# A change to a kernel

A Trainium2 kernel in raw Bass. Each change is traced through the code before it is run; then its result is given, and at the end why.

## The inputs

From the reference program:

~~~python
kernel_name = 'mk_adaln_d1_jaxref_r8_675754'
_drawn_inputs = setup_inputs
def setup_inputs(seed: int=0):
    np.random.seed(seed)
    _w = jnp.asarray
    def _L0_attn_setup():
        import jax, jax.numpy as jnp
        import numpy as np
        B, S, H_DIM = (2, 256, 256)
        N_HEADS, D_HEAD = (16, 128)
        key = jax.random.key(seed)
        k1, k2, k3 = jax.random.split(key, 3)
        x = jax.random.normal(k1, (B, S, H_DIM), dtype=jnp.float32)
        w_qkv = jax.random.normal(k2, (H_DIM, 3 * N_HEADS * D_HEAD), dtype=jnp.float32) * 0.02
        w_o = jax.random.normal(k3, (N_HEADS * D_HEAD, H_DIM), dtype=jnp.float32) * 0.02
        return {'x': x, 'w_qkv': w_qkv, 'w_o': w_o}
    _L0_attn_in = _L0_attn_setup()
    def _L0_ffn_setup():
        import jax, jax.numpy as jnp
        import numpy as np
        DIM = 256
        HID = 704
        ZERO_POINT = 128.0
        def _qlinear(x, wq, scale):
            W = (wq.astype(jnp.float32) - ZERO_POINT) * scale[:, None]
            return jnp.einsum('bsd,hd->bsh', x, W)
        key = jax.random.key(seed)
        ks = jax.random.split(key, 7)
        B, S = (4, 256)
        sg = jax.random.uniform(ks[1], (HID,)) * (0.02 / np.sqrt(DIM)) + 0.0001
        su = jax.random.uniform(ks[3], (HID,)) * (0.02 / np.sqrt(DIM)) + 0.0001
        sd = jax.random.uniform(ks[5], (DIM,)) * (0.02 / np.sqrt(HID)) + 0.0001
        return {'x': jax.random.normal(ks[0], (B, S, DIM), dtype=jnp.float32), 'wq_gate': jax.random.randint(ks[2], (HID, DIM), 0, 32, dtype=jnp.int32), 's_gate': sg, 'wq_up': jax.random.randint(ks[4], (HID, DIM), 0, 32, dtype=jnp.int32), 's_up': su, 'wq_down': jax.random.randint(ks[6], (DIM, HID), 0, 32, dtype=jnp.int32), 's_down': sd}
    _L0_ffn_in = _L0_ffn_setup()
    _L0_c = _w((lambda *s: np.random.randn(*s).astype(np.float32) * 0.05)(2, 256))
    _L0_wmod = _w((lambda *s: np.random.randn(*s).astype(np.float32) * 0.05)(256, 6 * 256) * 256 ** (-0.5))
    _d = {'L0_attn_x': _L0_attn_in['x'], 'L0_attn_w_qkv': _L0_attn_in['w_qkv'], 'L0_attn_w_o': _L0_attn_in['w_o'], 'L0_ffn_wq_gate': _L0_ffn_in['wq_gate'], 'L0_ffn_s_gate': _L0_ffn_in['s_gate'], 'L0_ffn_wq_up': _L0_ffn_in['wq_up'], 'L0_ffn_s_up': _L0_ffn_in['s_up'], 'L0_ffn_wq_down': _L0_ffn_in['wq_down'], 'L0_ffn_s_down': _L0_ffn_in['s_down'], 'L0_c': _L0_c, 'L0_wmod': _L0_wmod}
    _x0 = _d['L0_attn_x']
    _d['L0_attn_x'] = jax.random.normal(jax.random.fold_in(jax.random.key(seed), 1), (2, 1024, 256), dtype=_x0.dtype)
    del _x0
    return _d
def setup_inputs(seed=0):
    import zlib
    import numpy as np
    out = dict(_drawn_inputs(seed))
    spreads = {}
    factors = {'L0_ffn_s_gate': 8.0, 'L0_ffn_s_up': 8.0, 'L0_ffn_s_down': 8.0}
    for name, (base, spread) in spreads.items():
        noise = np.random.default_rng([zlib.crc32(name.encode()), seed]).standard_normal(out[name].shape)
        drawn = base * np.exp(spread * noise) if base else spread * noise
        out[name] = jnp.asarray(drawn.astype(out[name].dtype))
    for name, factor in factors.items():
        out[name] = (out[name] * factor).astype(out[name].dtype)
    return out
~~~

## The kernel

This version passes the check below. Parts that the changes do not touch are left out, as marked.

~~~python
from contextlib import ExitStack
import concourse.bass as bass
from concourse import mybir
F32 = mybir.dt.float32
F32R = mybir.dt.float32r
I32 = mybir.dt.int32
ALU = mybir.AluOpType
ACT = mybir.ActivationFunctionType
AX = mybir.AxisListType
P = 128
BANK = 512
EPS = 1e-5
ZERO_POINT = 128.0
GATE_MIN = 0.25
def adaln_block(nc, x_d, w_qkv_d, w_o_d, wq_gate_d, s_gate_d, wq_up_d, s_up_d, wq_down_d, s_down_d,
                c_d, wmod_d, out_d):
    B, S, D = x_d.shape
    DH = 128
    NH = w_o_d.shape[0] // DH
    HID = wq_gate_d.shape[0]
    SCALE = float(DH) ** -0.5
    DC = D // P
    QT = S // P
    NT = B * QT
    PAIRS = NH // 2
    UNITS = 2 * B
    STEPS = UNITS * QT
    HF = HID // P
    HR = HID - HF * P
    HK = HF + 1
    GU = 2 * HF + 1
    TB = BANK // P
# ... lines 33 to 71 stand in the diff
            return ctx.enter_context(nc.sbuf_tensor(name, shape, dt))
        def pb(name, shape):
            return ctx.enter_context(nc.psum_tensor(name, shape, F32))
        def sem(name):
            return ctx.enter_context(nc.semaphore(name))
# ... lines 77 to 81 left out
        prob = sb("prob", [P, 4, S])
        psumw = sb("psumw", [P, 2, S])
        praw = sb("praw", [P, 2, BANK])
        ysc = sb("ysc", [P, 2, 2 * D])
        wraw = sb("wraw", [P, 3, DC, 2 * DH])
# ... lines 87 to 91 left out
        wvTh = sb("wvTh", [P, 2, DC, P], F32R)
        wvTl = sb("wvTl", [P, 2, DC, P], F32R)
        mvoh = sb("mvoh", [P, DC, 2 * D], F32R)
        mvol = sb("mvol", [P, DC, 2 * D], F32R)
        wguh = sb("wguh", [P, DC, GU * P], F32R)
# ... lines 97 to 100 left out
        ident = sb("ident", [P, P])
        ones = sb("ones", [P, 2])
        gates = sb("gates", [P, 2, B, D])
# ... lines 104 to 111 left out
        rstd = sb("rstd", [P, NT])
        nmax = sb("nmax", [P, 4])
        zsum = sb("zsum", [P, 4])
# ... lines 115 to 128 stand in the diff
        acth = qk[:, 0, 0:3, :].rearrange("p a n -> p (a n)").rearrange("p (k n) -> p k n", k=HK)
        actl = qk[:, 1, 0:3, :].rearrange("p a n -> p (a n)").rearrange("p (k n) -> p k n", k=HK)
        ffnraw = ysc[:, :, :]
        silg = prob[:, 0, :].rearrange("p (a n) -> p a n", a=2)
        act32 = prob[:, 1, :].rearrange("p (a n) -> p a n", a=2)
        score = [pb(f"score{i}", [P, 2, BANK]) for i in range(2)]
        proj = pb("proj", [P, BANK])
        misc = pb("misc", [P, BANK])
# ... lines 137 to 143 stand in the diff
        wmod_in = [sem(f"wmod_in{m}") for m in range(2)] + [sem("wmodg_in")]
        wqkv_in, wo_in = sem("wqkv_in"), sem("wo_in")
        stored = sem("stored")
# ... lines 147 to 152 stand in the diff
        proj_mm, proj_read, proj_hi, first_lo, proj_lo = (sem(n) for n in (
# ... lines 154 to 188 stand in the diff
                return P, n * P, wguh[:, c, s * P:(s + n) * P], wgul[:, c, s * P:(s + n) * P]
            _, k, n, rows = bank
            return (rows, n * D, wdh[0:rows, k:k + n, :].rearrange("p k d -> p (k d)"),
                    wdl[0:rows, k:k + n, :].rearrange("p k d -> p (k d)"))
# ... lines 193 to 198 left out
        def _(sp):
# ... lines 200 to 225 left out
            for n, (w_d, s_d) in enumerate(((wq_gate_d, s_gate_d), (wq_up_d, s_up_d))):
# ... lines 227 to 230 left out
                with nc.allow_non_contiguous_dma(reason="one scale per row"):
                    sp.dma_start(sgu[:, n * HF:(n + 1) * HF],
                                 s_d[0:HF * P].rearrange("(k p) -> p k", p=P)).then_inc(ffnw_in, 16)
                    sp.dma_start(sgu[rem, 2 * HF:GU],
                                 s_d[HF * P:HID].rearrange("(p a) -> p a", a=1)).then_inc(ffnw_in, 16)
# ... lines 236 to 245 stand in the diff
                load_wo(p + 1)
            with sp.Fori(0, PAIRS - 1) as p:
                next_pair(p)
            for t in range(NT):
                sp.wait_ge(out_done, t + 1)
# ... lines 251 to 253 left out
        def _(pool):
# ... lines 255 to 274 left out
            def y_add(n, i, b):
                t = b * QT + i
                pool.wait_ge(y_scaled, n + 1)
                if i == 0:
                    pool.wait_ge(attn_zero, 1)
                for a in range(2):
                    if a:
                        pool.wait_ge(y_added, n * 2 + 1)
# ... lines 283 to 288 stand in the diff
                pool.wait_ge(pool_chain, 2 + t + 1)
                nc.gpsimd.tensor_tensor(x[:, t, :], x[:, t, :], attn[:, t, :], ALU.add).then_inc(resid_done, 1)
            def rstd_block(m, n):
                tiles = slice(n * TB, (n + 1) * TB)
                pool.wait_ge(stats_done, m * NB + n + 1)
                nc.gpsimd.tensor_tensor(rstd[:, tiles], mv[:, tiles, 1], minus_half[:, :], ALU.pow)\
                  .then_inc(rstd_done, 1)
# ... lines 296 to 305 left out
            for c in range(DC):
                nc.gpsimd.tensor_scalar(wdraw[:, c, :], wd_i[:, c, :], -ZERO_POINT, sdn[:, c:c + 1],
                                        ALU.add, ALU.mult).then_inc(ffnw_f, 1)
            def pair(p, first, last):
                for t in range(STEPS):
# ... lines 311 to 318 stand in the diff
                          .then_inc(ffnw_lo, 1)
                    if t == WO_AT:
                        split_wo(p)
# ... lines 322 to 343 stand in the diff
            for n in range(NB * HK):
                k = n % HK
                rows = P if k < HF else HR
# ... lines 347 to 352 left out
        def _(act):
# ... lines 354 to 384 left out
            def hT_blocks(m, n):
                for c in range(DC):
                    hT_block(m, n, c)
# ... lines 388 to 390 left out
                hT_blocks(0, n)
            for g in range(4):
                proj_out(g, 0, g, (proj, misc)[g % 2])
# ... lines 394 to 401 stand in the diff
                for a in range(2):
                    last = nc.scalar.activation(ysc[:, i % 2, a * D:(a + 1) * D],
# ... lines 404 to 420 stand in the diff
                        if k >= 2:
                            act.wait_ge(ffnw_lo, k - 1)
                        nc.scalar.activation(raw, ybank[k % 2][0:rows, 0:cols], ACT.Copy)\
                          .then_inc(ffnw_read, 1)
                        act.wait_ge(ffnw_read, k + 1)
# ... lines 426 to 448 stand in the diff
                    if not (first and t < 4):
                        act.wait_ge(acc_done, p * STEPS + t - 3)
                    nc.scalar.activation(prob[:, t % 4, :], score[t % 2][:, :, :], ACT.Exp,
                                         bias=nmax[:, t % 4:t % 4 + 1], scale=1.0,
                                         accum_out=zsum[:, t % 4:t % 4 + 1]).then_inc(exp_done, 1)
            pair(0, True, False)
            with act.Fori(1, PAIRS - 1) as p:
# ... lines 456 to 472 stand in the diff
                rows = P if k < HF else HR
                act.wait_ge(act_done, n + 1)
# ... lines 475 to 485 left out
        def _(pe):
            def three(out, stat_hi, stat_lo, mov_hi, mov_lo, start, stop):
                nc.tensor.matmul(out, stat_hi, mov_hi, start=start, stop=False)
                nc.tensor.matmul(out, stat_hi, mov_lo, start=False, stop=False)
                return nc.tensor.matmul(out, stat_lo, mov_hi, start=False, stop=stop)
            def modulation(m):
# ... lines 492 to 494 left out
                for n, kind in enumerate((3 * m, 3 * m + 1)):
                    for c2 in range(DC):
                        at = (n * DC + c2) * B
                        for c in range(DC):
                            last = nc.tensor.matmul(misc[:, at:at + B],
# ... lines 500 to 514 stand in the diff
                if m == 1 and n >= 1:
                    pe.wait_ge(act_done, n * HK - 1)
                for c in chunks:
                    for t in range(TB):
                        last = nc.tensor.transpose(xnT_bank(m, n, c)[:, t * P:(t + 1) * P],
                                                   xn_of(m, n)[:, t, c * P:(c + 1) * P], ident[:, :])
                    last.then_inc(xnT_mm, 1)
# ... lines 522 to 561 left out
            def run_y(n, i, m, b, bank=None, after=None):
                c, part = m // 3, m % 3
                if m == 0:
                    signal, count = after or (y_scaled, n + i - 1)
                    if not isinstance(count, int) or count > 0:
                        pe.wait_ge(signal, count)
                st, mov = ((hTh, mvoh), (hTh, mvol), (hTl, mvoh))[part]
                t = b * QT + i
                last = nc.tensor.matmul((ybank[i % 2] if bank is None else bank)[:, :], st[:, c, t * P:(t + 1) * P], mov[:, c, :],
# ... lines 571 to 609 stand in the diff
                        last = nc.tensor.transpose(dst[:, i * P:(i + 1) * P],
                                                   wgu_f[:, s + i, c * P:(c + 1) * P], ident[:, :])
                else:
                    _, k0, n, rows = bank
                    for i in range(n):
                        for c in range(DC):
                            last = nc.tensor.transpose(
                                dst[0:rows, i * D + c * P:i * D + (c + 1) * P],
                                wdraw[:, c, (k0 + i) * P:(k0 + i) * P + rows], ident[:, :])
                last.then_inc(ffnw_mm, 1)
            def pair(p, first, last):
                for t in range(STEPS):
# ... lines 622 to 629 stand in the diff
                        else:
                            pe.wait_ge(proj_lo, p * (4 * UNITS) + 4 * j)
                    if not (first and t < 2):
                        pe.wait_ge(exp_done, p * STEPS + t - 1)
                    run_scores(t, j % 2, t % 2)
                    if not (last and ahead >= UNITS):
                        if ahead >= UNITS and g == half == 0:
                            pe.wait_ge(wqk_lo, p * 2 + 3 + (ahead - UNITS))
# ... lines 638 to 695 stand in the diff
            def run_down(nb):
                if nb:
                    pe.wait_ge(down_free, TB * nb)
                else:
                    pe.wait_ge(y_direct, QT - YP)
                for ks in (range(HF - 1), range(HF - 1, HK)):
                    for t in range(TB):
                        tile = slice(t * P, (t + 1) * P)
                        for k in ks:
                            rows = P if k < HF else HR
                            if t == 0:
                                pe.wait_ge(act_lo, nb * HK + k + 1)
                            last = three(down[t], acth[0:rows, k, tile], actl[0:rows, k, tile],
# ... lines 709 to 719 stand in the diff
        @block.vector
        def _(dve):
            links = [0]
            def link(ins):
                links[0] += 1
                ins.then_inc(dve_chain, 1)
                dve.wait_ge(dve_chain, links[0])
# ... lines 727 to 729 left out
            def statistics(n):
                tiles = range(n * TB, (n + 1) * TB)
                for t in tiles:
                    last = nc.vector.bn_stats(stats[:, t, :], x[:, t, :])
                link(last)
                for t in tiles:
                    last = nc.vector.bn_aggr(mv[:, t, :], stats[:, t, :])
                link(last)
                at = slice(tiles[0], tiles[-1] + 1)
                nc.vector.tensor_scalar_add(mv[:, at, 1], mv[:, at, 1], EPS).then_inc(stats_done, 1)
            def normalise(m, n):
                dve.wait_ge(rstd_done, m * NB + n + 1)
                if m and n or n == 2:
                    dve.wait_ge(xnT_mm, (m * NB + n) * DC)
                for t in range(TB):
                    tt = n * TB + t
                    nc.vector.tensor_scalar(xn_of(m, n)[:, t, :], x[:, tt, :], mv[:, tt, 0:1],
                                            rstd[:, tt:tt + 1], ALU.subtract, ALU.mult).then_inc(xn_done, 1)
# ... lines 748 to 759 left out
            def split_hTs(m, n):
                for c in range(DC):
                    split_hT(m, n, c)
            def first_split(g):
                w, cols = g // 2, slice(g % 2 * BANK, (g % 2 + 1) * BANK)
                dve.wait_ge(proj_hi, g + 1)
                nc.vector.tensor_tensor(qk[:, 0, 2 * w + 1, cols], praw[:, g % 2, :],
# ... lines 767 to 781 stand in the diff
                statistics(n)
            normalise(0, 0)
# ... lines 784 to 802 left out
            def run_acc(p, t):
# ... lines 804 to 807 left out
                else:
                    dve.wait_ge(acc_done, p * STEPS + t)
                    last = nc.vector.scalar_tensor_tensor(psumw[:, par, :], prob[:, buf, :],
                                                          rz[:, buf:buf + 1], psumw[:, par, :],
                                                          ALU.mult, ALU.add)
                last.then_inc(acc_done, 1)
# ... lines 814 to 848 stand in the diff
            with dve.Fori(1, PAIRS - 1) as p:
                pair(p, False, False)
# ... lines 851 to 854 left out
            def residual(t):
                i = t % QT
                if i < YP:
                    dve.wait_ge(y_added, (y_count(PAIRS, 0) + i + 1) * 2)
                else:
# ... lines 860 to 868 stand in the diff
                for a in range(2):
                    last = nc.vector.scalar_tensor_tensor(
                        attn[:, t, :], ylast[i][:, a * D:(a + 1) * D], colsum[:, UNITS - 2 + a, i:i + 1],
                        attn[:, t, :], ALU.mult, ALU.add)
                    if a == 0:
                        link(last)
                last.then_inc(y_direct, 1)
# ... lines 876 to 882 stand in the diff
                nc.vector.tensor_tensor(act32[0:rows, n % 2, :], up[0:rows, :], silg[0:rows, n % 2, :],
                                        ALU.mult).then_inc(act_done, 1)
            def finish(t):
                dve.wait_ge(down_mm, t + 1)
                nc.vector.tensor_tensor(attn[:, t, :], down[t % TB], gates[:, 1, t // QT, :], ALU.mult)\
                  .then_inc(down_free, 1)
# ... lines 889 to 901 stand in the diff
                for k in range(HK):
                    ffn_mult(nb * HK + k)
# ... lines 904 to 935 left out
~~~

## The check

Each version is built for the chip and then run in the instruction-level simulator with its race detector on. The run must end, and the outputs must be finite and agree with the reference within bounds. A version can fail by a data race, a semaphore race, a deadlock, NaN or inf, wrong values, a read of memory that it has not written, or a refusal by the build. The simulator fills memory that was never written with NaN and refuses most reads of bytes that still belong to an earlier tile.

## Change 1, to the kernel above

~~~diff
--- before.py
+++ after.py
@@ -33,39 +33,42 @@
     NB = NT // TB
     assert B == 2 and D == 256 and S == 1024 and NH % 2 == 0 and HR == 64
     UNIT = [(0, 0), (1, 0), (0, 1), (1, 1)]
-    CSTEP = 3
-    T_AT, M0_AT, M1_AT = 5, 12, 14
-    T_EV, M0_EV, M1_EV = 6, 13, 15
-    WO_AT, WQK_AT = 8, (2 * QT + 2, 3 * QT + 2)
+    CSTEP, CEV = 3, (3, 5)
+    T_AT, M0_AT, M1_AT = 6, 13, 14
+    T_EV, M0_EV, M1_EV = 7, 14, 15
+    WO_AT, WQK_AT = 9, (2 * QT + 1, 3 * QT + 1)
     YM = 3 * DC
-    YRANGE = [(0, M0_AT), (M1_EV, STEPS - 1)]
+    YRANGE = [(0, M0_AT - 1), (M1_EV, STEPS - 1)]
     YSUM = [CSTEP, 2 * QT + CSTEP]
-    def y_schedule(phase):
+    def y_schedule(phase, last=False):
         t0, t1 = YRANGE[phase]
-        other = {t: 8 for t in range(CSTEP, STEPS, QT)}
-        other.update({T_AT: 2, M0_AT: 6})
+        other = {t: 2 for t in range(STEPS) if t % QT in (CSTEP, CSTEP + 1) or t == T_AT}
+        if not last:
+            other.update({t: 3 + other.get(t, 0) for t in range(STEPS - QT - 1, STEPS)})
         done = {t0 - 1: 0}
         for t in range(t0, t1 + 1):
-            load = QT * YM - done[t - 1] + sum(other.get(u, 0) for u in range(t, t1 + 1))
-            n = max(0, -(-load // (t1 - t + 1)) - other.get(t, 0))
-            limit = 3 if t == M1_EV else 2 * YM if t <= YSUM[phase] + 1 else QT * YM
-            done[t] = min(done[t - 1] + n, limit) if t < t1 else QT * YM
+            goal, end = (2 * YM, YSUM[phase] + 1) if t <= YSUM[phase] + 1 else (QT * YM, t1)
+            load = goal - done[t - 1] + sum(other.get(u, 0) for u in range(t, end + 1))
+            n = max(0, -(-load // (end - t + 1)) - other.get(t, 0))
+            done[t] = min(done[t - 1] + n, 3 if t == M1_EV else goal) if t < end else goal
         return done
     YDONE = [y_schedule(phase) for phase in range(2)]
-    def y_matmuls(t):
+    YDONE_LAST = [y_schedule(phase, True) for phase in range(2)]
+    def y_matmuls(t, last=False):
         for phase, (t0, t1) in enumerate(YRANGE):
             if t0 <= t <= t1:
-                return phase, range(YDONE[phase][t - 1], YDONE[phase][t])
+                done = (YDONE_LAST if last else YDONE)[phase]
+                return phase, range(done[t - 1], done[t])
         return 0, range(0)
-    def y_scales(t):
+    def y_scales(t, last=False):
         tiles = []
         for phase in range(2):
             for i in range(QT):
-                done = min(u for u, n in YDONE[phase].items() if n >= (i + 1) * YM)
-                if t == max(done + 1, YSUM[phase]):
+                done = min(u for u, n in (YDONE_LAST if last else YDONE)[phase].items() if n >= (i + 1) * YM)
+                if t == max(done + 1, YSUM[phase] + (1 if i == 1 else 0)):
                     tiles.append((phase, i))
         return tiles
-    assert y_scales(STEPS) == [(1, QT - 1)]
+    assert y_scales(STEPS) == y_scales(STEPS, True) == [(1, QT - 1)]
     ctx = ExitStack()
     with ctx:
         def sb(name, shape, dt=F32):
@@ -115,14 +118,14 @@
         rz = sb("rz", [P, 4])
         colsum = sb("colsum", [P, UNITS, QT])
         wmod = prob[:, 0:3, :].rearrange("p a n -> p (a n)").rearrange("p (c n) -> p c n", c=DC)
+        gtmp = wraw[:, 0:2, :, :].rearrange("p w c n -> p (w c n)")
         htmp = [attn[:, NT - TB:NT, :].rearrange("p (a t) d -> p a (t d)", a=2),
-                prob[:, 3, :].rearrange("p (a n) -> p a n", a=2)]
+                gtmp.rearrange("p (a n) -> p a n", a=2)]
         xn_praw, xn_ysc = (m[:, :, :].rearrange("p a n -> p (a n)").rearrange("p (t d) -> p t d", t=TB)
                            for m in (praw, ysc))
         xn_prob = prob[:, 3, :].rearrange("p (t d) -> p t d", t=TB)
         scbc = woraw[:, :, :].rearrange("p a n -> p (a n)").rearrange("p (c b n) -> p c b n", c=DC, b=B)
         wgate = gates[:, :, :, :]
-        gtmp = psumw[:, 1, :].rearrange("p (g b d) -> p g b d", g=2, b=B)
         wgu_f = attn[:, 0:GU, :]
         wgu_i = attn[:, 0:GU, :].bitcast(I32)
         wd_i = wdraw[:, :, :].bitcast(I32)
@@ -137,7 +140,7 @@
         ybank = [pb(f"ybank{i}", [P, BANK]) for i in range(2)]
         four = [score[0][:, 0, :], score[0][:, 1, :], score[1][:, 0, :], score[1][:, 1, :]]
         YP = QT // 2
-        ylast = [ybank[0], proj, ybank[1], four[0], four[1], ybank[0], proj, ybank[1]]
+        ylast = [ybank[0], proj, four[0], four[1], ybank[1], ybank[0], proj, ybank[1]]
         down = [ybank[0][:, 0:D], ybank[1][:, 0:D], proj[:, 0:D], misc[:, 0:D]]
         x_in = [sem(f"x_in{i}") for i in range(NB)]
         c_in, ffnw_in = sem("c_in"), sem("ffnw_in")
@@ -147,6 +150,7 @@
         const_done, pool_chain, dve_chain = sem("const_done"), sem("pool_chain"), sem("dve_chain")
         siluc_done, scbc_done, mod_mm, gate_mm, gate_read, mod_done = (sem(n) for n in (
             "siluc_done", "scbc_done", "mod_mm", "gate_mm", "gate_read", "mod_done"))
+        gates_done = sem("gates_done")
         stats_done, rstd_done, xn_done = sem("stats_done"), sem("rstd_done"), sem("xn_done")
         xnT_mm, hT_hi, hT_lo = sem("xnT_mm"), sem("hT_hi"), sem("hT_lo")
         wqk_hi, wqk_lo, wo_hi, wo_lo = sem("wqk_hi"), sem("wqk_lo"), sem("wo_hi"), sem("wo_lo")
@@ -154,35 +158,42 @@
             "proj_mm", "proj_read", "proj_hi", "first_lo", "proj_lo"))
         score_mm, max_done, exp_done, rz_done, acc_done = (sem(n) for n in (
             "score_mm", "max_done", "exp_done", "rz_done", "acc_done"))
-        misc_mm, misc_hi, misc_free = sem("misc_mm"), sem("misc_hi"), sem("misc_free")
+        sums_mm, sums_done = sem("sums_mm"), sem("sums_done")
+        wvo_mm, wvo_hi, wvo_lo = sem("wvo_mm"), sem("wvo_hi"), sem("wvo_lo")
         y_mm, y_scaled, y_added, y_direct, resid_done = (sem(n) for n in (
             "y_mm", "y_scaled", "y_added", "y_direct", "resid_done"))
-        ffnw_f, ffnw_mm, ffnw_read, ffnw_hi, ffnw_lo, attn_zero = (sem(n) for n in (
-            "ffnw_f", "ffnw_mm", "ffnw_read", "ffnw_hi", "ffnw_lo", "attn_zero"))
+        ffnw_f, ffnw_mm, ffnw_read, ffnw_hi, ffnw_lo, ffnw_split, attn_zero = (sem(n) for n in (
+            "ffnw_f", "ffnw_mm", "ffnw_read", "ffnw_hi", "ffnw_lo", "ffnw_split", "attn_zero"))
         gu_mm, sil_done, act_done, act_hi, act_lo = (sem(n) for n in (
             "gu_mm", "sil_done", "act_done", "act_hi", "act_lo"))
         down_mm, down_free, out_done = sem("down_mm"), sem("down_free"), sem("out_done")
         def f32(ap):
             return ap.bitcast(F32)
+        WVO = 1 + DC
         def y_count(p, phase):
             return p * 2 * QT + (0 if phase else -QT)
-        MISC = 7
-        M_T, M_C0, M_M0, M_M1, M_C1, M_C2, M_C3 = range(MISC)
+        def sums_count(p, j, half):
+            return p * (2 * UNITS) + 2 * j + half + 1
         def xn_of(m, n):
             return (xn_praw, xn_ysc, xn_ysc, xn_prob)[n] if m == 0 else xn_praw
         def xnT_bank(m, n, c):
             if m == 0:
                 return four[n * DC + c] if n < 2 else (misc, ybank[0], ybank[1], misc)[(n - 2) * DC + c][:, :]
-            return four[c if n else DC + c]
-        def misc_n(p, what):
-            return p * MISC + what + 1
+            return four[DC + c]
         def proj_at(t):
             return (t + 1) // QT + 1, (t + 1) % QT // 2, (t + 1) % 2
         ffn_banks = [("gu", c, s, min(4, GU - s)) for c in range(DC) for s in range(0, GU, 4)]
         ffn_banks += [("dn", k, min(2, HF - k), P) for k in range(0, HF, 2)] + [("dn", HF, 1, HR)]
-        FFN_AT, GATE_AT = 4, 3
-        assert FFN_AT + len(ffn_banks) < YRANGE[1][0]
+        FFN_AT = dict(enumerate((4, 6, 8, 10, 11, 12, 14, 16, 22, 24)))
+        FFN_OF = {t: k for k, t in FFN_AT.items()}
+        FFN_Y = 2 * -(-GU // 4)
+        GATE_AT = (3, 5)
+        assert len(ffn_banks) == len(FFN_AT) and DC == 2
         HT_AT = {2: 0, 3: 1}
+        GUARD_AT = (4, 6, 8, 10)
+        STAT_AT, NORM_AT = 28, 30
+        def gu_bank(n, half):
+            return four[2 * ((n + 1) % 2) + half]
         def ffn_views(bank):
             if bank[0] == "gu":
                 _, c, s, n = bank
@@ -236,10 +247,10 @@
             sp.dma_start(wd_i, wq_down_d.rearrange("(c p) k -> p c k", p=P)).then_inc(ffnw_in, 16)
             with nc.allow_non_contiguous_dma(reason="one scale per row"):
                 sp.dma_start(sdn[:, :], s_down_d.rearrange("(c p) -> p c", p=P)).then_inc(ffnw_in, 16)
-            sp.wait_ge(gate_mm, 1)
+            sp.wait_ge(gate_mm, 2)
             load_wo(0)
             def next_pair(p):
-                sp.wait_ge(misc_mm, misc_n(p, M_T))
+                sp.wait_ge(wvo_mm, p * WVO + 1)
                 sp.wait_ge(wqk_lo, p * 2 + 2)
                 load_qkv(p + 1)
                 sp.wait_ge(wo_lo, p + 1)
@@ -283,6 +294,8 @@
                     nc.gpsimd.tensor_tensor(attn[:, t, :], attn[:, t, :], ysc[:, i % 2, a * D:(a + 1) * D],
                                             ALU.add).then_inc(y_added, 1)
             def residual(t):
+                if t == 0:
+                    pool.wait_ge(gates_done, 1)
                 pool.wait_ge(y_added, (y_count(PAIRS - 1, 1) + t + 1) * 2)
                 nc.gpsimd.tensor_tensor(attn[:, t, :], attn[:, t, :], gates[:, 0, 0, :], ALU.mult)\
                   .then_inc(pool_chain, 1)
@@ -311,8 +324,8 @@
                     ahead, g, half = proj_at(t)
                     if half and not (last and ahead >= UNITS):
                         proj_split(p * (4 * UNITS) + 4 * ahead + g, ahead % 2, g)
-                    k = t - 1 - FFN_AT
-                    if first and 0 <= k < len(ffn_banks):
+                    if first and FFN_OF.get(t - 1, FFN_Y) < FFN_Y:
+                        k = FFN_OF[t - 1]
                         rows, cols, hi, lo = ffn_views(ffn_banks[k])
                         pool.wait_ge(ffnw_hi, k + 1)
                         nc.gpsimd.tensor_tensor(lo, ffnraw[0:rows, k % 2, 0:cols], f32(hi), ALU.subtract)\
@@ -322,22 +335,23 @@
                     if t in WQK_AT and not last:
                         split_wqk(p + 1, WQK_AT.index(t))
                     if first and t == YRANGE[1][0]:
-                        pool.wait_ge(ffnw_mm, len(ffn_banks))
+                        pool.wait_ge(ffnw_mm, FFN_Y)
                         nc.gpsimd.memset(attn[:, :, :], 0.0).then_inc(attn_zero, 1)
                     if t == 0 and not first:
                         y_add(y_count(p, 0) - 1, QT - 1, 0)
-                    for phase, tile in y_scales(t):
+                    for phase, tile in y_scales(t, last):
                         if not (first and phase == 0):
                             y_add(y_count(p, phase) + tile, tile, 1 - phase)
                             if last and phase:
                                 residual(tile)
+                    if last and t == STAT_AT:
+                        rstd_block(1, 0)
             pair(0, True, False)
             with pool.Fori(1, PAIRS - 1) as p:
                 pair(p, False, False)
             pair(PAIRS - 1, False, True)
             y_add(y_count(PAIRS, 0) - 1, QT - 1, 0)
             residual(QT - 1)
-            rstd_block(1, 0)
             for i in range(YP):
                 y_add(y_count(PAIRS, 0) + i, i, 1)
             rstd_block(1, 1)
@@ -394,8 +408,8 @@
             hT_blocks(0, 2)
             def y_scale(n, i, b, sums, bank=None):
                 act.wait_ge(y_mm, n + 1)
-                if i == 0:
-                    act.wait_ge(misc_free, sums)
+                if i % (QT // 2) == 0:
+                    act.wait_ge(sums_done, sums + (i > 0))
                 if not isinstance(n, int) or n >= 2:
                     act.wait_ge(y_added, n * 2 - 2)
                 bank = ybank[i % 2] if bank is None else bank
@@ -404,17 +418,33 @@
                                                 bank[:, a * D:(a + 1) * D], ACT.Copy,
                                                 scale=colsum[:, 2 * b + a, i:i + 1])
                 last.then_inc(y_scaled, 1)
+            def sum_rows(n, unit, half):
+                act.wait_ge(sums_mm, n)
+                for i in range(QT // 2):
+                    at = half * (QT // 2) + i
+                    tile = misc[:, i * P:(i + 1) * P]
+                    last = nc.scalar.activation(tile, tile, ACT.Copy, accum_out=colsum[:, unit, at:at + 1])
+                last.then_inc(sums_done, 1)
             def pair(p, first, last):
                 for t in range(STEPS):
-                    if first and t == GATE_AT + 1:
-                        act.wait_ge(gate_mm, 1)
-                        for n in range(2):
-                            nc.scalar.activation(gtmp[:, n, :, :], ybank[n][:, :], ACT.Copy)\
+                    for half in range(2):
+                        if t % QT == CEV[half] and not (first and t < QT):
+                            j = t // QT - 1
+                            sum_rows(sums_count(p, j, half), j % UNITS, half)
+                    for n in range(2):
+                        if first and t == GATE_AT[n] + 1:
+                            act.wait_ge(gate_mm, n + 1)
+                            nc.scalar.activation(gates[:, n, :, :], ybank[n][:, :], ACT.Copy)\
                               .then_inc(gate_read, 1)
                     if first and t in HT_AT:
                         hT_block(0, NB - 1, HT_AT[t])
-                    k = t - 1 - FFN_AT
-                    if first and 0 <= k < len(ffn_banks):
+                    if first and FFN_OF.get(t - 1, 0) >= FFN_Y:
+                        k = FFN_OF[t - 1]
+                        rows, cols, hi, _ = ffn_views(ffn_banks[k])
+                        act.wait_ge(ffnw_mm, k + 1)
+                        nc.scalar.activation(hi, misc[0:rows, 0:cols], ACT.Copy).then_inc(ffnw_hi, 1)
+                    elif first and t - 1 in FFN_OF:
+                        k = FFN_OF[t - 1]
                         rows, cols, hi, _ = ffn_views(ffn_banks[k])
                         raw = ffnraw[0:rows, k % 2, 0:cols]
                         act.wait_ge(ffnw_mm, k + 1)
@@ -426,23 +456,23 @@
                         nc.scalar.activation(hi, raw, ACT.Copy).then_inc(ffnw_hi, 1)
                     if t == 0 and not first:
                         y_scale(y_count(p, 0) - 1, QT - 1, 0, None)
-                    for phase, tile in y_scales(t):
+                    for phase, tile in y_scales(t, last):
                         if not (first and phase == 0):
                             y_scale(y_count(p, phase) + tile, tile, 1 - phase,
-                                    misc_n(p, M_C1 if phase else -1))
+                                    sums_count(p, 1 if phase else -1, 0))
+                    for c, at in enumerate((M0_EV, M1_EV)):
+                        if t == at:
+                            act.wait_ge(wvo_mm, p * WVO + 2 + c)
+                            nc.scalar.activation(mvoh[:, c, :], ybank[c][:, :], ACT.Copy).then_inc(wvo_hi, 1)
                     ahead, g, half = proj_at(t)
                     if half and not (last and ahead >= UNITS):
                         proj_out(p * (4 * UNITS) + 4 * ahead + g, ahead % 2, g)
                     if t == T_EV:
-                        act.wait_ge(misc_mm, misc_n(p, M_T))
-                        nc.scalar.activation(wvTh[:, :, :, :], misc[:, :], ACT.Copy).then_inc(misc_hi, 1)
+                        act.wait_ge(wvo_mm, p * WVO + 1)
+                        nc.scalar.activation(wvTh[:, :, :, :], misc[:, :], ACT.Copy).then_inc(wvo_hi, 1)
                     if t == WO_AT:
                         act.wait_ge(wo_in, p * 16 + 16)
                         nc.scalar.activation(woh[:, :, :], woraw[:, :, :], ACT.Copy).then_inc(wo_hi, 1)
-                    for c, at, what in ((0, M0_EV, M_M0), (1, M1_EV, M_M1)):
-                        if t == at:
-                            act.wait_ge(misc_mm, misc_n(p, what))
-                            nc.scalar.activation(mvoh[:, c, :], misc[:, :], ACT.Copy).then_inc(misc_hi, 1)
                     if t in WQK_AT and not last:
                         split_wqk(p + 1, WQK_AT.index(t))
                     act.wait_ge(max_done, p * STEPS + t + 1)
@@ -456,17 +486,18 @@
                 pair(p, False, False)
             pair(PAIRS - 1, False, True)
             y_scale(y_count(PAIRS, 0) - 1, QT - 1, 0, None)
+            hT_blocks(1, 0)
             for i in range(YP):
-                y_scale(y_count(PAIRS, 0) + i, i, 1, misc_n(PAIRS, -1), ylast[i])
-                if i == 1:
-                    hT_blocks(1, 0)
+                if i < 2:
+                    sum_rows(sums_count(PAIRS, -1, i), UNITS - 1, i)
+                y_scale(y_count(PAIRS, 0) + i, i, 1, sums_count(PAIRS, -1, 0), ylast[i])
             def ffn_act(n):
                 k = n % HK
                 rows = P if k < HF else HR
                 act.wait_ge(gu_mm, n + 1)
                 if n >= 2:
                     act.wait_ge(act_done, n - 1)
-                nc.scalar.activation(silg[0:rows, n % 2, :], four[2 * (n % 2)][0:rows, :], ACT.Silu)\
+                nc.scalar.activation(silg[0:rows, n % 2, :], gu_bank(n, 0)[0:rows, :], ACT.Silu)\
                   .then_inc(sil_done, 1)
             def ffn_hi(n):
                 k = n % HK
@@ -500,15 +531,15 @@
                                                     wmod[:, c, kind * D + c2 * P:kind * D + (c2 + 1) * P],
                                                     siluc[:, c, :], start=c == 0, stop=c == DC - 1)
                 last.then_inc(mod_mm, 1)
-            def gate_rows():
-                pe.wait_ge(scbc_done, 1)
-                pe.wait_ge(wmod_in[2], 32)
-                for n in range(2):
-                    for b in range(B):
-                        for c in range(DC):
-                            last = nc.tensor.matmul(ybank[n][:, b * D:(b + 1) * D], scbc[:, c, b, :],
-                                                    wgate[:, n, c, :],
-                                                    start=c == 0, stop=c == DC - 1)
+            def gate_rows(n):
+                if n == 0:
+                    pe.wait_ge(scbc_done, 1)
+                    pe.wait_ge(wmod_in[2], 32)
+                    pe.wait_ge(hT_hi, 3 * DC + 1)
+                for b in range(B):
+                    for c in range(DC):
+                        last = nc.tensor.matmul(ybank[n][:, b * D:(b + 1) * D], scbc[:, c, b, :],
+                                                wgate[:, n, c, :], start=c == 0, stop=c == DC - 1)
                 last.then_inc(gate_mm, 1)
             def transpose_xn(m, n, chunks=range(DC)):
                 pe.wait_ge(xn_done, m * NT + (n + 1) * TB)
@@ -571,39 +602,54 @@
                                         start=m == 0, stop=m == YM - 1)
                 if m == YM - 1:
                     last.then_inc(y_mm, 1)
-            def run_colsum(p, par, done, what):
-                pe.wait_ge(acc_done, done)
-                wait_misc(p, what)
-                for kt in range(QT):
-                    last = nc.tensor.matmul(misc[:, kt:kt + 1], psumw[:, par, kt * P:(kt + 1) * P],
-                                            ones[:, 0:1], start=True, stop=True)
-                last.then_inc(misc_mm, 1)
-            def wait_misc(p, what):
-                if what != M_T or not isinstance(p, int) or p > 0:
-                    pe.wait_ge(misc_free, misc_n(p, what) - 1)
-            def run_wvT(p):
+            def run_sums(p, j, half, ffn=0):
+                if ffn:
+                    pe.wait_ge(ffnw_split, ffn)
+                n = sums_count(p, j, half)
+                if half == 0:
+                    pe.wait_ge(acc_done, p * STEPS + (j + 1) * QT)
+                if half == 0 and j == 0:
+                    pe.wait_ge(wvo_lo, p * WVO + 1)
+                else:
+                    pe.wait_ge(sums_done, n - 1)
+                for i in range(QT // 2):
+                    at = half * (QT // 2) + i
+                    last = nc.tensor.transpose(misc[:, i * P:(i + 1) * P],
+                                               psumw[:, j % 2, at * P:(at + 1) * P], ident[:, :])
+                last.then_inc(sums_mm, 1)
+            def run_wvT(p, first):
                 pe.wait_ge(wqkv_in, p * 48 + 48)
-                wait_misc(p, M_T)
+                if not first:
+                    pe.wait_ge(sums_done, sums_count(p, -1, 1))
                 for a in range(2):
                     for c in range(DC):
                         at = (a * DC + c) * P
                         last = nc.tensor.transpose(misc[:, at:at + P], wraw[:, 2, c, a * DH:(a + 1) * DH],
                                                    ident[:, :])
-                last.then_inc(misc_mm, 1)
-            def run_mvo(p, c, what):
-                pe.wait_ge(wo_lo, p + 1)
-                wait_misc(p, what)
+                last.then_inc(wvo_mm, 1)
+            def run_mvo(p, c, first):
+                if c == 0:
+                    pe.wait_ge(wo_lo, p + 1)
+                    pe.wait_ge(wvo_lo, p * WVO + 1)
+                if first:
+                    pe.wait_ge(ffnw_read, FFN_Y - 1 + c)
+                else:
+                    pe.wait_ge(y_scaled, y_count(p, 1) - 1 + c)
                 for a in range(2):
-                    last = three(misc[:, a * D:(a + 1) * D], wvTh[:, a, c, :], wvTl[:, a, c, :],
+                    last = three(ybank[c][:, a * D:(a + 1) * D], wvTh[:, a, c, :], wvTl[:, a, c, :],
                                  woh[:, a, :], wol[:, a, :], True, True)
-                last.then_inc(misc_mm, 1)
+                last.then_inc(wvo_mm, 1)
             def run_ffn_transposes(k):
-                if k == 0:
-                    pe.wait_ge(gate_read, 2)
+                if k < 2:
+                    pe.wait_ge(gate_read, k + 1)
                     pe.wait_ge(ffnw_f, GU + DC)
-                if k >= 2:
+                elif 2 <= k < FFN_Y:
                     pe.wait_ge(ffnw_read, k - 1)
-                bank, dst = ffn_banks[k], ybank[k % 2]
+                elif k >= FFN_Y:
+                    pe.wait_ge(sums_done, sums_count(0, (FFN_AT[k] - CSTEP - 1) // QT - 1, 1))
+                    if k > FFN_Y:
+                        pe.wait_ge(ffnw_split, k - FFN_Y)
+                bank, dst = ffn_banks[k], ybank[k % 2] if k < FFN_Y else misc
                 if bank[0] == "gu":
                     _, c, s, n = bank
                     for i in range(n):
@@ -622,8 +668,8 @@
                     j, qt = t // QT, t % QT
                     ahead, g, half = proj_at(t)
                     if qt == CSTEP and not (first and j == 0):
-                        what = (-1, M_C0, M_C1, M_C2)[j]
-                        run_colsum(p, (j - 1) % 2, p * STEPS + j * QT, what)
+                        through_misc = [k for k, at in FFN_AT.items() if k >= FFN_Y and at < t]
+                        run_sums(p, j - 1, 0, len(through_misc) if first else 0)
                     if qt == 0:
                         if first and j == 0:
                             pe.wait_ge(first_lo, 4)
@@ -638,58 +684,44 @@
                         if first and ahead == 2 and g == half == 0:
                             pe.wait_ge(hT_lo, NB * DC)
                         run_proj(p * (4 * UNITS) + 4 * ahead + g, ahead % UNITS, g, half)
-                    phase, ms = y_matmuls(t)
+                    phase, ms = y_matmuls(t, last)
                     if not (first and phase == 0):
                         for m in ms:
                             if phase and m == 0:
-                                pe.wait_ge(misc_free, misc_n(p, M_M0))
-                                if first:
-                                    pe.wait_ge(ffnw_lo, len(ffn_banks))
+                                pe.wait_ge(wvo_lo, p * WVO + 2)
                             if phase and m == 3:
-                                pe.wait_ge(misc_free, misc_n(p, M_M1))
+                                pe.wait_ge(wvo_lo, p * WVO + 3)
                             run_y(y_count(p, phase), m // YM, m % YM, 1 - phase)
                     if first and t == 1:
                         transpose_xn(0, 3, (0,))
                     if first and t == 2:
                         pe.wait_ge(hT_hi, 2 * DC + 1)
                         transpose_xn(0, 3, (1,))
-                    if first and t == GATE_AT:
-                        pe.wait_ge(hT_hi, 3 * DC + 1)
-                        gate_rows()
-                    k = t - FFN_AT
-                    if first and 0 <= k < len(ffn_banks):
-                        run_ffn_transposes(k)
+                    if first and t in GATE_AT:
+                        gate_rows(GATE_AT.index(t))
+                    if first and t in FFN_OF:
+                        run_ffn_transposes(FFN_OF[t])
+                    if qt == CSTEP + 1 and not (first and j == 0):
+                        run_sums(p, j - 1, 1)
                     if t == T_AT:
-                        run_wvT(p)
+                        run_wvT(p, first)
                     if t == M0_AT:
-                        pe.wait_ge(misc_free, misc_n(p, M_T))
-                        run_mvo(p, 0, M_M0)
+                        run_mvo(p, 0, first)
                     if t == M1_AT:
-                        run_mvo(p, 1, M_M1)
+                        run_mvo(p, 1, first)
             pair(0, True, False)
             with pe.Fori(1, PAIRS - 1) as p:
                 pair(p, False, False)
             pair(PAIRS - 1, False, True)
-            n = y_count(PAIRS, 0)
-            last_but_one = (exp_done, PAIRS * STEPS - 1)
-            after = [(y_scaled, n - 1), (proj_read, PAIRS * 4 * UNITS), (y_scaled, n), last_but_one, last_but_one,
-                     (y_scaled, n + 1), (y_scaled, n + 2), (y_scaled, n + 3)]
-            for i in range(QT):
-                if i == YP + 1:
-                    run_colsum(PAIRS - 1, (UNITS - 1) % 2, PAIRS * STEPS, M_C3)
-                    pe.wait_ge(exp_done, PAIRS * STEPS)
-                    transpose_xn(1, 0)
-                for m in range(YM):
-                    run_y(n, i, m, 1, ylast[i], after[i])
-            def gate_up(nb):
+            def gate_up(nb, ks):
                 cols = slice(nb * BANK, (nb + 1) * BANK)
-                for k in range(HK):
+                for k in ks:
                     n = nb * HK + k
                     if n >= 2:
                         pe.wait_ge(act_done, n - 1)
                     for half, slot in enumerate((k, HF + k) if k < HF else (2 * HF,)):
                         for c in range(DC):
-                            last = three(four[2 * (n % 2) + half], wguh[:, c, slot * P:(slot + 1) * P],
+                            last = three(gu_bank(n, half), wguh[:, c, slot * P:(slot + 1) * P],
                                          wgul[:, c, slot * P:(slot + 1) * P], hTh[:, c, cols],
                                          hTl[:, c, cols], c == 0, c == DC - 1)
                     last.then_inc(gu_mm, 1)
@@ -709,11 +741,26 @@
                                          wdh[0:rows, k, :], wdl[0:rows, k, :], k == 0, k == HK - 1)
                         if k == HK - 1:
                             last.then_inc(down_mm, 1)
+            n = y_count(PAIRS, 0)
+            after = [(y_scaled, n - 1), (proj_read, PAIRS * 4 * UNITS), (exp_done, PAIRS * STEPS - 1),
+                     (exp_done, PAIRS * STEPS - 1), (y_scaled, n), (y_scaled, n + 1),
+                     (y_scaled, n + 2), (y_direct, 1)]
+            for i in range(QT):
+                if i == YP - 1:
+                    pe.wait_ge(exp_done, PAIRS * STEPS)
+                    transpose_xn(1, 0)
+                if i == YP + 1:
+                    run_sums(PAIRS - 1, UNITS - 1, 0)
+                    pe.wait_ge(hT_lo, (NB + 1) * DC)
+                    gate_up(0, (0,))
+                    run_sums(PAIRS - 1, UNITS - 1, 1)
+                for m in range(YM):
+                    run_y(n, i, m, 1, ylast[i], after[i])
             pe.wait_ge(y_scaled, n + YP)
-            pe.wait_ge(y_direct, 1)
             for nb in range(NB):
-                pe.wait_ge(hT_lo, NB * DC + (nb + 1) * DC)
-                gate_up(nb)
+                if nb:
+                    pe.wait_ge(hT_lo, (NB + nb + 1) * DC)
+                gate_up(nb, range(HK) if nb else range(1, HK))
                 if nb + 1 < NB:
                     transpose_xn(1, nb + 1)
                 run_down(nb)
@@ -767,15 +814,14 @@
                                         f32(qk[:, 0, 2 * w, cols]), ALU.subtract).then_inc(first_lo, 1)
             def gate_guard():
                 dve.wait_ge(gate_read, 2)
-                g = gtmp.rearrange("p g b d -> p (g b d)")
-                out = gates[:, :, :, :].rearrange("p g b d -> p (g b d)")
-                link(nc.vector.scalar_tensor_tensor(out, g, -1.0, g, ALU.mult, ALU.max))
+                g = gates[:, :, :, :].rearrange("p g b d -> p (g b d)")
+                link(nc.vector.scalar_tensor_tensor(gtmp, g, -1.0, g, ALU.mult, ALU.max))
                 yield
-                link(nc.vector.tensor_scalar_max(out, out, GATE_MIN))
+                link(nc.vector.tensor_scalar_max(gtmp, gtmp, GATE_MIN))
                 yield
                 link(nc.vector.tensor_scalar(g, g, 0.0, 2.0, ALU.is_ge, ALU.mult))
                 yield
-                link(nc.vector.scalar_tensor_tensor(out, g, -1.0, out, ALU.add, ALU.mult))
+                nc.vector.scalar_tensor_tensor(g, g, -1.0, gtmp, ALU.add, ALU.mult).then_inc(gates_done, 1)
                 yield
             for n in range(2):
                 dve.wait_ge(x_in[n], 16)
@@ -814,35 +860,41 @@
             def run_rz(p, t):
                 dve.wait_ge(exp_done, p * STEPS + t + 1)
                 nc.vector.reciprocal(rz[:, t % 4:t % 4 + 1], zsum[:, t % 4:t % 4 + 1]).then_inc(rz_done, 1)
-            def colsum_out(p, what, unit):
-                dve.wait_ge(misc_mm, misc_n(p, what))
-                nc.vector.tensor_copy(colsum[:, unit, :], misc[:, 0:QT]).then_inc(misc_free, 1)
-            def misc_lo(n, lo, hi):
-                dve.wait_ge(misc_hi, n + 1)
-                nc.vector.tensor_tensor(lo, misc[:, :], f32(hi), ALU.subtract).then_inc(misc_free, 1)
+            def statistics2(n):
+                dve.wait_ge(resid_done, (n + 1) * TB)
+                statistics(n)
+            def wvo_split(n, bank, lo, hi):
+                dve.wait_ge(wvo_hi, n + 1)
+                nc.vector.tensor_tensor(lo, bank[:, :], f32(hi), ALU.subtract).then_inc(wvo_lo, 1)
             def pair(p, first, last):
                 for t in range(STEPS):
                     j, qt = t // QT, t % QT
-                    if qt == CSTEP and not (first and j == 0):
-                        colsum_out(p, (-1, M_C0, M_C1, M_C2)[j], (j - 1) % UNITS)
                     run_max(p, t)
                     if first and t == 0:
                         normalise(0, 3)
                         split_hTs(0, 2)
                     if t == T_EV:
-                        misc_lo(p * 3, flat(wvTl), flat(wvTh))
-                    if t == M0_EV:
-                        misc_lo(p * 3 + 1, mvol[:, 0, :], mvoh[:, 0, :])
-                    if t == M1_EV:
-                        misc_lo(p * 3 + 2, mvol[:, 1, :], mvoh[:, 1, :])
+                        wvo_split(p * WVO, misc, flat(wvTl), flat(wvTh))
+                    for c, at in enumerate((M0_EV, M1_EV)):
+                        if t == at:
+                            wvo_split(p * WVO + 1 + c, ybank[c], mvol[:, c, :], mvoh[:, c, :])
+                    if first and FFN_OF.get(t - 1, 0) >= FFN_Y:
+                        rows, cols, hi, lo = ffn_views(ffn_banks[FFN_OF[t - 1]])
+                        dve.wait_ge(ffnw_hi, FFN_OF[t - 1] + 1)
+                        nc.vector.tensor_tensor(lo, misc[0:rows, 0:cols], f32(hi), ALU.subtract)\
+                          .then_inc(ffnw_split, 1)
                     if first and t in HT_AT:
                         split_hT(0, NB - 1, HT_AT[t])
-                    if first and t > GATE_AT + 1:
-                        next(guard, None)
+                    if last and t in GUARD_AT:
+                        next(guard)
                     if not (first and t < 2):
                         run_acc(p, t - 2)
                     if not (first and t < 1):
                         run_rz(p, t - 1)
+                    if last and t == STAT_AT:
+                        statistics2(0)
+                    if last and t == NORM_AT:
+                        normalise(1, 0)
             def flat(ap):
                 return ap[:, :, :, :].rearrange("p a c n -> p (a c n)")
             pair(0, True, False)
@@ -860,9 +912,6 @@
                     dve.wait_ge(y_direct, i - YP + 1)
                 link(nc.vector.tensor_tensor(attn[:, t, :], attn[:, t, :], gates[:, 0, 1, :], ALU.mult))
                 nc.vector.tensor_tensor(x[:, t, :], x[:, t, :], attn[:, t, :], ALU.add).then_inc(resid_done, 1)
-            def statistics2(n):
-                dve.wait_ge(resid_done, (n + 1) * TB)
-                statistics(n)
             def add_y(i):
                 t = (B - 1) * QT + i
                 dve.wait_ge(y_mm, y_count(PAIRS, 0) + i + 1)
@@ -876,7 +925,7 @@
             def ffn_mult(n):
                 k = n % HK
                 rows = P if k < HF else HR
-                up = four[2 * (n % 2) + 1] if k < HF else four[2 * (n % 2)][HR:2 * HR, :]
+                up = gu_bank(n, 1) if k < HF else gu_bank(n, 0)[HR:2 * HR, :]
                 dve.wait_ge(sil_done, n + 1)
                 if n >= 2:
                     dve.wait_ge(act_lo, n - 1)
@@ -889,13 +938,11 @@
                 dve.wait_ge(down_free, t + 1)
                 nc.vector.tensor_tensor(attn[:, t, :], attn[:, t, :], x[:, t, :], ALU.add)\
                   .then_inc(out_done, 1)
-            statistics2(0)
-            colsum_out(PAIRS - 1, M_C3, UNITS - 1)
-            normalise(1, 0)
+            split_hTs(1, 0)
+            statistics2(1)
             dve.wait_ge(y_added, y_count(PAIRS, 0) * 2)
+            dve.wait_ge(sums_done, sums_count(PAIRS, -1, 1))
             add_y(YP)
-            statistics2(1)
-            split_hTs(1, 0)
             for i in range(YP + 1, QT):
                 add_y(i)
             for nb in range(NB):
~~~

### Trace

1. Hunks, in order.
- Schedule: CEV, T/M0/M1/WO/WQK steps, `y_schedule(phase, last)`.
- `gtmp` moves from `psumw[:, 1]` to `wraw[:, 0:2]`, and `htmp[1]` from `prob[:, 3]` to `gtmp`.
- `ylast` reordered. New semaphores `gates_done`, `sums_*`, `wvo_*`, `ffnw_split`. FFN_AT becomes a table, and `gu_bank` swaps score banks.
- SP waits `gate_mm` 2 and `wvo_mm`. Pool: `gates_done`, last-pair `rstd_block`, six `ffnw_lo`.
- ACT: `sum_rows` in `misc`, gates copied in place, mvo read from `ybank`.
- PE: transposes replace the ones matmul, mvo goes to `ybank`, the tail issues `gate_up(0,(0,))` early.
- DVE: guard, statistics and normalise move into the last pair.

2. Constants: QT=8, STEPS=32, YM=6, HF=5, GU=11, HK=6. There are 6+3+1=10 banks, matching ten FFN_AT entries, with FFN_Y=6. Phase 0 YDONE for t=0..12 is 4,7,10,11,12,18,22,27,32,37,42,45,48, so scales fall at 3,5,6,8,9,10,11,13. Phase 1 (not last) gives 3,6,9,12,12,12,19,25,28,31,34,37,38,39,42,45,48, with scales at 19,20,22,23,25,27,30,32. The last pair gives 16,20,24,28,32,36,38,39,42,45,48 from t=21, with scales at 19,20,23,24,26,27,30,32. Both asserts hold.

3. Can `run_y` deadlock on `y_scaled`? Tile 5 of phase 0 starts at t=8 and needs tile 3, scaled at ACT step 8, whose matmuls ended at PE step 7. In phase 1, tile 4 starts at t=22 and needs tile 2, scaled at ACT 22 from matmuls ending at 21. Each ACT step asks only for earlier PE work. No cycle.

4. Who owns `misc`? For p>0: sums j=-1 at t=3,4 (ACT 3,5), wvT at 6 after `sums_done` 8p, sums j=0 at 11 after `wvo_lo` 3p+1, half 1 after `sums_done` n-1. In pair 0, bank 6 at t=14 waits `sums_done` 2 (ACT 13). Bank 7 at 16 waits split 1, and sums at 19 wait split 2. Bank 8 at 22 waits `sums_done` 4 and split 2, bank 9 at 24 waits split 3, and sums at 27 wait split 4. The first wvT at t=6 has no own wait, but PE has waited `exp_done` 5, hence `max_done` 5, behind ACT and DVE step 3 work. All closed.

5. Does `sum_rows` compute the same value? Before, ones contracted the partitions of psumw for each column. Now each 128x128 block is transposed and summed along the free dim by `accum_out`, which is the same sum. The in-place fp32 write to PSUM is legal for ScalarE (the Trainium skill's PSUM page). Unit `j % UNITS` matches the colsum readers; tile 4 waits `sums+1`, half 1.

6. DVE no longer waits for PE's read of `psumw` before reusing that half. Is the overwrite ordered? Unit j+2 accumulates from DVE step 8(j+2)+2, behind `exp_done` waits of that unit. ACT reached those exps after waiting `sums_mm` at 8(j+1)+5. The chain PE, ACT, DVE closes it.

7. mvo in `ybank`. c=0 waits `y_scaled` 16p-1 (tile 6, bank 0), c=1 waits 16p (tile 7, bank 1). First pair: `ffnw_read` 5 and 6, banks 4 and 5. Phase 1 starts after `wvo_lo` 3p+2; m=3 waits 3p+3, before tile 1 takes `ybank[1]`. `mvoh` is overwritten only after `wvo_mm` 3p+2, behind all phase 0 matmuls.

8. The removed `ffnw_lo` wait guarded `ysc`, which is also `ffnraw`. Could ACT's writes from step 19 on hit Pool's bank 5 read? Pool does that at step 13, then the unit 2 split at step 14. PE at t=16 waits `proj_lo` 8, which counts that split, and ACT's step 19 follows y_mm issued later. Ordered transitively.

9. Gates. `gates` holds the weights `wgate`. `gate_rows(n)` reads only `wgate[:, n]`, and ACT overwrites `gates[:, n]` after `gate_mm` n+1, so row 1's weights survive. FFN bank 0 waits `gate_read` 1 and bank 1 waits 2. SP's `load_wo(0)` overwrites scbc after `gate_mm` 2. The guard makes |g|, clamps it, makes 2·(g≥0), and forms (that−1)·clamp: same result. Four `next` calls meet four yields. Pool waits `gates_done`, and DVE's later reads follow `resid_done` 4, which is behind it.

10. `gtmp` on `wraw[:, 0:2]` is 2·2·256=1024 floats, as needed. The last reload is for the last pair, and its splits run at steps 17 and 25 of the pair before; PE at t=31 waits `wqk_lo` 2p+4, before DVE's guard step 4. `htmp`'s index is in left-out lines; the m=1 use falls after the guard.

11. Early statistics. DVE step 28 waits `resid_done` 4; residual(3) is on Pool at step 24. Pool step 28 waits `stats_done` NB+1, issued at DVE 28. `normalise(1, 0)` at 30 writes `praw`; its last Pool reader is step 22, ahead of `rstd_done`. No cycle and no race.

12. Tail. `four[0]`, `four[1]` wait `exp_done` PAIRS*STEPS-1; the xn transposes use `four[2]`, `four[3]` after the last exp. Tile 4 takes `ybank[1]` after `y_scaled` n. The i=5 sums wait 126, matching ACT's 127. ACT runs `hT_blocks(1, 0)` first, fed by PE at i=3; DVE's split gives `hT_lo` 10; `gate_up` n=0 then reuses `four[2:4]`. Half 1 waits 127, which ACT gives before y_scale(0). Tiles 5, 6, 7 wait n+1, n+2 and `y_direct` 1, matching `ybank[0]`, `proj`, `ybank[1]`. hTh tiles 0-3 do not meet the b=1 reads of 8-15.

13. FFN banks. n=1 uses `four[0:2]` after `y_scaled` n+4. `transpose_xn(1, 1)` waits `act_done` 5, freeing n=4's `four[2:4]`; n=5 uses `four[0]`, and n=6 waits `hT_lo`. For nb=2, `act_done` 11 frees n=10. `down[3]`, misc, follows `y_direct` 4, behind `sums_done` 128.

14. The riskiest new access is ACT's write of `ysc` without a direct `ffnw_lo` wait, closed by PE's `proj_lo` wait at t=16. No fault was found; the forecast is a pass, with the residue in the unseen `htmp` index.

Verdict before the run: it passes the check (chance of passing: 85 in 100).

### Result

The version passed the check.

## Why change 1 passed

A near version deadlocked:

~~~text
DeadlockException: Deadlock detected!
simulate(): machine quiescent with 44 timeline(s) still parked — deadlock:
  core 0 I-226: parked on SemWait { wait: SyncWait { sync_type: semaphore, id: 148, ant_name: Some("y_scaled"), wait_mode: sem_ge_imm, wait_value: Some(1), wait_reg: None }, receive_overhead_ns: 8 }
  core 0 I-2503: parked on SemWait { wait: SyncWait { sync_type: semaphore, id: 143, ant_name: Some("sums_done"), wait_mode: sem_ge_imm, wait_value: Some(3), wait_reg: None }, receive_overhead_ns: 29 }
~~~

From that version to this one:

~~~diff
--- before.py
+++ after.py
@@ -34,5 +34,5 @@
     assert B == 2 and D == 256 and S == 1024 and NH % 2 == 0 and HR == 64
     UNIT = [(0, 0), (1, 0), (0, 1), (1, 1)]
-    CSTEP, CEV = 3, (4, 5)
+    CSTEP, CEV = 3, (3, 5)
     T_AT, M0_AT, M1_AT = 6, 13, 14
     T_EV, M0_EV, M1_EV = 7, 14, 15
@@ -461,4 +461,8 @@
                             y_scale(y_count(p, phase) + tile, tile, 1 - phase,
                                     sums_count(p, 1 if phase else -1, 0))
+                    for c, at in enumerate((M0_EV, M1_EV)):
+                        if t == at:
+                            act.wait_ge(wvo_mm, p * WVO + 2 + c)
+                            nc.scalar.activation(mvoh[:, c, :], ybank[c][:, :], ACT.Copy).then_inc(wvo_hi, 1)
                     ahead, g, half = proj_at(t)
                     if half and not (last and ahead >= UNITS):
@@ -470,8 +474,4 @@
                         act.wait_ge(wo_in, p * 16 + 16)
                         nc.scalar.activation(woh[:, :, :], woraw[:, :, :], ACT.Copy).then_inc(wo_hi, 1)
-                    for c, at in enumerate((M0_EV, M1_EV)):
-                        if t == at:
-                            act.wait_ge(wvo_mm, p * WVO + 2 + c)
-                            nc.scalar.activation(mvoh[:, c, :], ybank[c][:, :], ACT.Copy).then_inc(wvo_hi, 1)
                     if t in WQK_AT and not last:
                         split_wqk(p + 1, WQK_AT.index(t))
~~~

The easiest place to break is ACT waiting on a count that ACT itself raises. In pair 0, step 19, `y_scales` gives phase 1, tile 0, because `YSUM` is 2·8+3 = 19. `y_scale` then waits on `sums_done` for `sums_count(0, 1, 0)` = 0+2+0+1 = 3. The third increment comes from `sum_rows` for unit 1, half 0.

With `CEV` at (3, 5), 19 % 8 = 3, so `sum_rows` stands earlier in that same ACT step. Its own wait, `sums_mm` 3, is met by `run_sums`, which PE issues at step 19 ahead of that step's scores. Half 1 comes at step 21, before tile 4 is scaled at 25.

With (4, 5), `sum_rows` stands in step 20, behind the wait it must satisfy. ACT's queue is in order, so it parks for ever. The message fits this: I-2503 is parked on `sums_done` 3. It does not name the engine, and PE's half 1 sums at step 20 wait for the same count, so I-2503 may be either wait; both are starved by the same missing increment. I-226, parked on `y_scaled` 1, is likely Pool's `y_add`, starved by the scale that never ran. The rule, that an in-order queue cannot wait for its own later increment, follows from the code and the Trainium skill's strict FIFO for ScalarE; the message confirms the semaphore and value.

The trace in hindsight. No step decided the real risk: tile 0's `sums_done` wait was never set against `sum_rows` in ACT's own order. Step 4 has the sums steps, and step 5 checks only tile 4.

Step 3, "Each ACT step asks only for earlier PE work": false; `sum_rows` at step 19 waits for `sums_mm` 3 from PE's step 19.
Step 12, "the i=5 sums wait 126, matching ACT's 127": with 8 pairs and 8 counts each, they are 62 and 63; "Half 1 waits 127" is 63.
Step 13, "`sums_done` 128": it is 64.
Step 14 names the `ysc` write as riskiest; the near run points to `sums_done`.

Step 10 left `htmp`'s index to left-out lines; the pass settles that for the simulator. Running on a chip: not run.

To carry over. When a change moves a producer onto the engine that also waits for its count, compare their program order at the first step where both fall, here step 19 of pair 0, including the order inside one step.
